# A change to a kernel

A Trainium2 kernel in Tile for eight cores. Each change is traced through the code before it is run; then its result is given, and at the end why.

## The inputs

From the reference program:

~~~python
kernel_name = 'mk_seq_postln_d1_jaxref_r8_536120'
~~~

The reference program's inputs, by name, type and shape, before any split over the cores:

~~~text
L0_attn_x: bfloat16 [1, 1024, 256]
L0_attn_w_aq: bfloat16 [16, 256, 128]
L0_attn_w_ak: bfloat16 [16, 256, 128]
L0_attn_w_av: bfloat16 [16, 256, 128]
L0_attn_w_ao: bfloat16 [16, 128, 256]
L0_ffn_router_w: bfloat16 [16, 256]
L0_ffn_router_bias: bfloat16 [16]
L0_ffn_Wu: bfloat16 [16, 256, 128]
L0_ffn_Wg: bfloat16 [16, 256, 128]
L0_ffn_Wd: bfloat16 [16, 128, 256]
L0_ffn_Su: bfloat16 [1, 256, 256]
L0_ffn_Sg: bfloat16 [1, 256, 256]
L0_ffn_Sd: bfloat16 [1, 256, 256]
~~~

## The kernel

This version passes the check below.

~~~python
import numpy as np
import ml_dtypes
from concourse import mybir
import concourse.bass as bass
BF = mybir.dt.bfloat16
F32 = mybir.dt.float32
F32R = mybir.dt.float32r
AF = mybir.ActivationFunctionType
ALU = mybir.AluOpType
T, M, D, NE = 1024, 256, 128, 16
CORES = ("core_a", "core_b", "hbm")
def input_shard_spec():
    return {
        "L0_attn_w_aq": (CORES, None, None),
        "L0_attn_w_ak": (CORES, None, None),
        "L0_attn_w_av": (CORES, None, None),
    }
def _consts():
    pos = np.arange(T, dtype=np.float32)
    dims = np.arange(D // 2, dtype=np.float32)
    freq = np.power(np.float32(1250.0), -dims / np.float32(D // 2)).astype(np.float32)
    rad = (pos[:, None] * freq[None, :]).astype(np.float32)
    cos = np.cos(rad).T
    sin = np.sin(rad).T
    cs = np.stack([sin, cos], 1).reshape(64, 2, 4, 256).transpose(0, 2, 1, 3).reshape(64, 4 * 512)
    ident = np.eye(128, dtype=np.float32)
    j = np.arange(128)[:, None]
    i = np.arange(128)[None, :]
    mask = np.where(i < j, -1e30, 0.0)
    cs = np.concatenate([cs, cs], 0)
    return np.ascontiguousarray(cs.astype(np.float32)), np.concatenate([ident, mask], 1).astype(ml_dtypes.bfloat16), ident
def kernel(tc, ins, outs):
    nc = tc.nc
    out = outs[0]
    x = ins["L0_attn_x"]
    cs_np, im_np, id_np = _consts()
    cs_d = nc.inline_tensor(cs_np, name="rope_cs")
    im_d = nc.inline_tensor(im_np, name="ident_mask")
    id_d = nc.inline_tensor(id_np, name="ident_f")
    groups = [list(range(8))]
    with (
        tc.sbuf_pool(name="sb", bufs=1) as sb,
        tc.sbuf_pool(name="wk", bufs=2) as wk,
        tc.psum_pool(name="pb", bufs=6) as pb,
        tc.psum_pool(name="po", bufs=2) as po,
    ):
        xs = sb.tile([128, 8, M], BF, name="xs")
        imt = sb.tile([128, 256], BF, name="imt")
        idf = sb.tile([128, 128], F32, name="idf")
        wq = sb.tile([128, 2, 2, 128], BF, name="wq")
        wk_ = sb.tile([128, 2, 2, 128], BF, name="wk_")
        wv = sb.tile([128, 2, 2, 128], BF, name="wv")
        cs = sb.tile([128, 4, 768], F32, name="cs")
        xr = x[0].rearrange("(b p) m -> p b m", p=128)
        def load_cs(eng, u):
            eng.dma_start(out=cs[:, u, 0:512], in_=cs_d[:, u * 512:(u + 1) * 512])
        nc.sync.dma_start(out=xs[:, 0:2], in_=xr[:, 0:2])
        nc.scalar.dma_start(out=imt[:], in_=im_d[:])
        nc.sync.dma_start(out=wk_[:], in_=ins["L0_attn_w_ak"].rearrange("h (p c) d -> p h c d", c=2))
        nc.scalar.dma_start(out=xs[:, 6:8], in_=xr[:, 6:8])
        load_cs(nc.sync, 0)
        nc.scalar.dma_start(out=wq[:], in_=ins["L0_attn_w_aq"].rearrange("h (p c) d -> p h c d", c=2))
        load_cs(nc.sync, 3)
        nc.sync.dma_start(out=xs[:, 2:6], in_=xr[:, 2:6])
        load_cs(nc.sync, 1)
        load_cs(nc.sync, 2)
        nc.sync.dma_start(out=wv[:], in_=ins["L0_attn_w_av"].rearrange("h (p c) d -> p h c d", c=2))
        nc.sync.dma_start(out=idf[:], in_=id_d[:])
        ident = imt[:, 0:128]
        mask = imt[:, 128:256]
        pid = nc.sync.partition_id()
        xo = sb.tile([64, 2, M], BF, name="xo")
        xh = x[0].rearrange("(g t) m -> t g m", g=2)
        nc.sync.dma_start(out=xo[:], in_=xh[bass.ds(pid * 64, 64)])
        wao = sb.tile([128, 16, M], BF, name="wao")
        nc.sync.dma_start(out=wao[:], in_=ins["L0_attn_w_ao"].rearrange("h d m -> d h m"))
        rwT = sb.tile([NE, M], BF, name="rwT")
        nc.sync.dma_start(out=rwT[:], in_=ins["L0_ffn_router_w"][:, :])
        rb = sb.tile([64, NE], BF, name="rb")
        nc.sync.dma_start(out=rb[:], in_=ins["L0_ffn_router_bias"][:].rearrange("(o e) -> o e", o=1).broadcast_to([64, NE]))
        wu = sb.tile([128, NE, 2, 128], BF, name="wu")
        wg = sb.tile([128, NE, 2, 128], BF, name="wg")
        nc.sync.dma_start(out=wu[:], in_=ins["L0_ffn_Wu"].rearrange("e (p c) f -> p e c f", c=2))
        nc.sync.dma_start(out=wg[:], in_=ins["L0_ffn_Wg"].rearrange("e (p c) f -> p e c f", c=2))
        su_w = sb.tile([128, 2, 256], BF, name="su_w")
        sg_w = sb.tile([128, 2, 256], BF, name="sg_w")
        nc.sync.dma_start(out=su_w[:], in_=ins["L0_ffn_Su"][0].rearrange("(p c) f -> p c f", c=2))
        nc.sync.dma_start(out=sg_w[:], in_=ins["L0_ffn_Sg"][0].rearrange("(p c) f -> p c f", c=2))
        wd = sb.tile([128, NE, M], BF, name="wd")
        nc.sync.dma_start(out=wd[:], in_=ins["L0_ffn_Wd"].rearrange("e f m -> f e m"))
        sd_w = sb.tile([128, 2, M], BF, name="sd_w")
        nc.sync.dma_start(out=sd_w[:], in_=ins["L0_ffn_Sd"][0].rearrange("(b f) m -> f b m", b=2))
        xT = sb.tile([128, 2, T], BF, name="xT")
        rot = {nm: sb.tile([128, 2, 2, T], BF, name="rot_" + nm) for nm in "qk"}
        va = sb.tile([128, 8, 2, 258], F32R, name="va")
        one32 = sb.tile([128, 32], F32, name="one32")
        nc.gpsimd.memset(one32[:], 1.0)
        nc.vector.tensor_copy(va[:, :, :, 256:258], one32[:].rearrange("p (b h o) -> p b h o", b=8, h=2))
        pT = sb.tile([128, 20, 2, 256], F32R, name="pT")
        send = [sb.tile([128, 8, 2, 2, 64], BF, name=f"send{g}") for g in range(2)]
        recv = [sb.tile([128, 8, 2, 2, 64], BF, name=f"recv{g}") for g in range(2)]
        w2 = {}
        def w_relayout(nm, w, engs):
            w_r = sb.tile([128, 2, 2, 2, 64], BF, name="w_r" + nm)
            for half in range(2):
                engs[half](w_r[:, :, half], w[:, :, :, half * 64:(half + 1) * 64].rearrange("p h c d -> p c h d"))
            w2[nm] = w_r
        def a_t(u):
            ts = slice(u * 256, (u + 1) * 256)
            tp = po.tile([128, 2, 256], BF, name="tp", tag="o")
            for cc in range(2):
                for b in range(2):
                    nc.tensor.transpose(tp[:, cc, b * 128:(b + 1) * 128], xs[:, u * 2 + b, cc::2], ident)
            (nc.vector.tensor_copy if u == 0 else nc.scalar.copy)(xT[:, :, ts], tp[:])
        fs = {}
        def a_neg(u):
            nc.scalar.mul(cs[:, u, 512:768], cs[:, u, 0:256], -1.0)
        def a_mm(u, nm):
            ts = slice(u * 256, (u + 1) * 256)
            ps = pb.tile([128, 2, 256], F32, name="ps", tag="big")
            for half in range(2):
                for cc in range(2):
                    nc.tensor.matmul(ps[:, half], lhsT=w2[nm][:, cc, half].rearrange("p h d -> p (h d)"),
                                     rhs=xT[:, cc, ts], start=(cc == 0), stop=(cc == 1))
            fs[u, nm, "ps"] = ps
        def a_m(u, nm):
            ps = fs.pop((u, nm, "ps"))
            m = wk.tile([128, 2, 2, 256], F32, name="m", tag="m", bufs=4)
            nc.vector.tensor_mul(m[:, 1], ps[:], cs[:, u, 0:512].rearrange("p (s t) -> p s t", s=2))
            nc.vector.tensor_mul(m[:, 0], ps[:], cs[:, u, 256:768].rearrange("p (s t) -> p s t", s=2))
            f = wk.tile([128, 2, 256], F32, name="f", tag="f", bufs=3)
            (nc.vector if (u, nm) == (3, "q") else nc.gpsimd).tensor_tensor(out=f[:], in0=m[:, :, 0], in1=m[:, :, 1], op=ALU.add)
            fs[u, nm] = f
        def a_hl(u, nm):
            ts = slice(u * 256, (u + 1) * 256)
            f = fs.pop((u, nm))
            nc.scalar.copy(rot[nm][:, 0, :, ts], f[:])
            eng = nc.vector if (u == 3 or nm == "k") else nc.gpsimd
            eng.tensor_tensor(out=rot[nm][:, 1, :, ts], in0=f[:], in1=rot[nm][:, 0, :, ts], op=ALU.subtract)
        def a_v(u):
            ps = po.tile([128, 2, 256], F32, name="vps", tag="o")
            for b in range(2):
                tb = u * 2 + b
                for cc in range(2):
                    nc.tensor.matmul(ps[:, b], lhsT=xT[:, cc, tb * 128:(tb + 1) * 128],
                                     rhs=wv[:, :, cc, :], start=(cc == 0), stop=(cc == 1))
            pv = ps[:].rearrange("p b (h d) -> p b h d", h=2)
            tb = u * 2
            nc.scalar.copy(va[:, tb:tb + 2, :, 0:128], pv)
            fs[u, "v"] = pv
        def a_vl(u):
            tb = u * 2
            pv = fs.pop((u, "v"))
            nc.vector.tensor_sub(va[:, tb:tb + 2, :, 128:256], pv, va[:, tb:tb + 2, :, 0:128])
        def pidx(u, jb):
            return u * (u + 1) + jb
        def s_c(u, jp):
            sp = [pb.tile([128, 2, 256], F32, name=f"sp{h}", tag="big") for h in range(2)]
            diag = jp == u
            for k in range(2):
                jb = 2 * jp + k
                off = max(0, jb - 2 * u) * 128
                js = slice(jb * 128, (jb + 1) * 128)
                isl = slice(u * 256 + off, (u + 1) * 256)
                terms = [(half, kl, ql) for kl, ql in ((0, 0), (1, 0), (0, 1)) for half in range(2)]
                for n, (half, kl, ql) in enumerate(terms):
                    for h in range(2):
                        hp = slice(h * 64, (h + 1) * 64)
                        nc.tensor.matmul(sp[h][:, k, off:256], lhsT=rot["k"][hp, kl, half, js],
                                         rhs=rot["q"][hp, ql, half, isl], start=(n == 0), stop=(n == 5 and not diag))
                if diag:
                    for h in range(2):
                        nc.tensor.matmul(sp[h][:, k, off:off + 128], lhsT=ident, rhs=mask, start=False, stop=True)
            i0 = pidx(u, 2 * jp)
            for h in range(2):
                if not diag:
                    nc.scalar.activation(pT[:, i0:i0 + 2, h], sp[h][:], AF.Exp, scale=1.0 / 128.0)
                else:
                    nc.scalar.activation(pT[:, i0, h], sp[h][:, 0], AF.Exp, scale=1.0 / 128.0)
                    nc.scalar.activation(pT[:, i0 + 1, h, 128:256], sp[h][:, 1, 128:256], AF.Exp, scale=1.0 / 128.0)
        ots, ons = {}, {}
        def o_p(u, n):
            k, h = n // 2, n % 2
            ib = 2 * u + k
            op = pb.tile([128, 258], F32, name="op", tag="big")
            for jb in range(ib + 1):
                nc.tensor.matmul(op[:], lhsT=pT[:, pidx(u, jb), h, k * 128:(k + 1) * 128], rhs=va[:, jb, h, :],
                                 start=(jb == 0), stop=(jb == ib))
            rs = rsa[:, 4 * u + n:4 * u + n + 1]
            nc.vector.reciprocal(rs, op[:, 256:257])
            tl = wk.tile([128, 128], F32, name="tl", tag="tl", bufs=3)
            nc.scalar.activation(tl[:], op[:, 128:256], AF.Copy, scale=rs)
            ons[u, n] = op, rs, tl
        def o_n(u, n):
            op, rs, tl = ons[u, n]
            on = wk.tile([128, 128], F32, name="on", tag="on", bufs=4)
            nc.vector.scalar_tensor_tensor(out=on[:], in0=op[:, 0:128], scalar=rs, in1=tl[:],
                                           op0=ALU.mult, op1=ALU.add)
            ons[u, n] = on
        def o_t(u, n):
            if n == 0:
                ots[u] = po.tile([128, 2, 2, 128], F32, name="ot", tag="o")
            k, h = n // 2, n % 2
            nc.tensor.transpose(ots[u][:, h, k, :], ons.pop((u, n))[:], idf[:])
        def o_e(u):
            ot = ots.pop(u)
            s4 = slice(4 * (u % 2), 4 * (u % 2) + 4)
            hi, lo = (send[u // 2][:, s4, l].rearrange("p s h t -> p h s t") for l in range(2))
            otv = ot[:].rearrange("p h k (s t) -> p h (k s) t", t=64)
            nc.scalar.copy(hi, otv)
            nc.vector.tensor_sub(lo, otv, hi)
        def exchange(g):
            with tc.collective(replica_groups=groups, shared_outs=[recv[g][:]], sems=1) as cc:
                (s0,) = cc.sems
                n = cc.remote_dma_broadcast_einops(recv[g][:].rearrange("p r l h t -> p r (l h t)"),
                                                   send[g][:].rearrange("p s l h t -> p s (l h t)"),
                                                   remote_sem=s0, rearrange="R p S f -> S p R f")
                cc.wait_inc(s0, n, acquire=[recv[g][:]])
        rw = sb.tile([128, 2, NE], F32, name="rw")
        nhalf = sb.tile([64, 1], F32, name="nhalf")
        nc.gpsimd.memset(nhalf[:], -0.5)
        hT = [sb.tile([128, NE + 2, 64], BF, name=f"hT{g}") for g in range(2)]
        every = [sb.tile([64, 8, M + 2], BF, name=f"every{g}") for g in range(2)]
        rsa = sb.tile([128, 16], F32, name="rsa")
        def prep():
            rtp = po.tile([128, 2, NE], BF, name="rtp", tag="o")
            for c in range(2):
                nc.tensor.transpose(rtp[:, c, :], rwT[:, c::2], ident[0:NE, 0:NE])
            nc.vector.tensor_copy(rw[:], rtp[:])
        st = {}
        ones = sb.tile([128, 1], BF, name="ones")
        nc.gpsimd.memset(ones[:], 1.0)
        warm = sb.tile([128, 512], BF, name="warm")
        nc.gpsimd.memset(warm[:], 0.0)
        def spin(n):
            wp = pb.tile([128, 512], F32, name="wp", tag="big")
            for _ in range(n):
                nc.tensor.matmul(wp[:], lhsT=warm[:, 0:128], rhs=warm[:], start=True, stop=True)
        def ln_stats(g, src):
            bs = wk.tile([64, 6], F32, name="bs", tag="bs")
            nc.vector.bn_stats(out=bs[:], in_=src[:].rearrange("p c m -> p (c m)"))
            mv = wk.tile([64, 2], F32, name="mv", tag="mv")
            nc.vector.bn_aggr(out=mv[:], in_=bs[:])
            ve = wk.tile([64, 1], F32, name="ve", tag="ve")
            nc.vector.tensor_scalar(out=ve[:], in0=mv[:, 1:2], scalar1=1e-5, scalar2=None, op0=ALU.add)
            rstd = wk.tile([64, 1], F32, name="rstd", tag="rstd")
            nc.gpsimd.tensor_tensor(out=rstd[:], in0=ve[:], in1=nhalf[:], op=ALU.pow)
            st[g, "mv"], st[g, "rstd"], st[g, "src"] = mv, rstd, src
        def ln_norm(g, dst):
            nc.vector.tensor_scalar(out=dst, in0=st[g, "src"][:], scalar1=st[g, "mv"][:, 0:1], scalar2=st[g, "rstd"][:],
                                    op0=ALU.subtract, op1=ALU.mult)
        def r_mm(g, cc):
            if cc == 0:
                st[g, "rT"] = po.tile([128, 2, 64], F32, name="rT", tag="o")
            rT = st[g, "rT"]
            for c in (cc,):
                nc.tensor.matmul(rT[:, c], lhsT=xo[:, g, c::2], rhs=ident[0:64, 0:64], start=True, stop=False)
                for h in range(16):
                    for l in range(2):
                        nc.tensor.matmul(rT[:, c], lhsT=wao[:, h, c::2], rhs=recv[g][:, h // 2, l, h % 2],
                                         start=False, stop=(l == 1 and h == 15))
            if cc == 1:
                rv = wk.tile([128, 2, 64], F32, name="rv", tag="rv")
                nc.vector.tensor_copy(rv[:], rT[:])
                st[g, "rv"] = rv
        def r_t(g):
            rp = po.tile([64, 2, 128], F32, name="rp", tag="o")
            for c in range(2):
                nc.tensor.transpose(rp[:, c], st[g, "rv"][:, c], idf[:])
            ln_stats(g, rp)
        def x_n(g):
            x1 = wk.tile([64, 2, 128], F32, name="x1", tag="x1")
            ln_norm(g, x1[:])
            st[g, "x1"] = x1
        def x_t(g):
            x1 = st[g, "x1"]
            xp = po.tile([128, 2, 64], F32, name="xp", tag="o")
            for c in range(2):
                nc.tensor.transpose(xp[:, c], x1[:, c], idf[0:64, 0:64])
            x1Tf = wk.tile([128, 2, 64], F32, name="x1Tf", tag="x1Tf", bufs=2)
            nc.vector.tensor_copy(x1Tf[:], xp[:])
            x1T = wk.tile([128, 2, 64], BF, name="x1T", tag="x1T", bufs=2)
            nc.scalar.copy(x1T[:], x1Tf[:])
            st[g, "x1T"], st[g, "x1Tf"] = x1T, x1Tf
        def route(g):
            lg = pb.tile([64, NE], F32, name="lg", tag="big")
            for c in range(2):
                nc.tensor.matmul(lg[:], lhsT=st[g, "x1Tf"][:, c, :], rhs=rw[:, c, :], start=(c == 0), stop=(c == 1))
            lb = wk.tile([64, NE], F32, name="lb", tag="lb")
            nc.vector.tensor_add(lb[:], lg[:], rb[:])
            m8 = wk.tile([64, 8], F32, name="m8", tag="m8")
            nc.vector.max(out=m8[:], in_=lb[:])
            mk = wk.tile([64, NE], F32, name="mk", tag="mk")
            nc.vector.tensor_scalar(out=mk[:], in0=lb[:], scalar1=m8[:, 1:2], scalar2=None, op0=ALU.is_ge)
            ml = wk.tile([64, NE], F32, name="ml", tag="ml")
            ssum = wk.tile([64, 1], F32, name="ssum", tag="ssum")
            nc.vector.scalar_tensor_tensor(out=ml[:], in0=lg[:], scalar=-0.5, in1=mk[:], op0=ALU.mult, op1=ALU.mult, accum_out=ssum[:])
            th = wk.tile([64, NE], F32, name="th", tag="th")
            nc.scalar.activation(th[:], lg[:], AF.Tanh, bias=ssum[:])
            hm = wk.tile([64, NE], F32, name="hm", tag="hm")
            nc.vector.tensor_scalar(out=hm[:], in0=th[:], scalar1=1.0, scalar2=0.5, op0=ALU.add, op1=ALU.mult)
            comb = wk.tile([64, NE], BF, name="comb", tag="comb")
            nc.vector.tensor_mul(comb[:], hm[:], mk[:])
            st[g, "comb"] = comb
        def shared(g):
            x1T = st[g, "x1T"]
            ug = pb.tile([128, 2, 2, 64], F32, name="ug", tag="big")
            for k, w in ((0, su_w), (1, sg_w)):
                for b in range(2):
                    for c in range(2):
                        nc.tensor.matmul(ug[:, k, b], lhsT=w[:, c, b * 128:(b + 1) * 128], rhs=x1T[:, c, :],
                                         start=(c == 0), stop=(c == 1))
            sl = wk.tile([128, 512], BF, name="sl", tag="sl")
            nc.scalar.activation(sl[:, 0:128], ug[:, 0].rearrange("p a b -> p (a b)"), AF.Silu)
            nc.vector.tensor_mul(hT[g][:, NE:NE + 2, :].rearrange("p a b -> p (a b)"), sl[:, 0:128], ug[:, 1].rearrange("p a b -> p (a b)"))
        def up(g, q):
            x1T = st[g, "x1T"]
            for k, w in ((1, wg), (0, wu)):
                ug = pb.tile([128, 512], F32, name="ug", tag="big")
                for e in range(8):
                    for c in range(2):
                        nc.tensor.matmul(ug[:, e * 64:(e + 1) * 64], lhsT=w[:, 8 * q + e, c, :], rhs=x1T[:, c, :],
                                         start=(c == 0), stop=(c == 1))
                st[g, k, q] = ug
        def glu_c(g, q):
            comb = st[g, "comb"]
            cbp = pb.tile([128, 512], F32, name="cbp", tag="big")
            for e in range(8):
                nc.tensor.matmul(cbp[:, e * 64:(e + 1) * 64], lhsT=comb[:, 8 * q + e:8 * q + e + 1].broadcast_to([64, 128]),
                                 rhs=ident[0:64, 0:64], start=True, stop=True)
            cb = wk.tile([128, 512], BF, name="cb", tag="cb")
            nc.scalar.copy(cb[:], cbp[:])
            gc = wk.tile([128, 512], BF, name="gc", tag="gc")
            nc.vector.tensor_mul(gc[:], cb[:], st[g, 1, q][:])
            st[g, "gc", q] = gc
        def glu_s(g, q):
            sl = wk.tile([128, 512], BF, name="sl", tag="sl")
            nc.scalar.activation(sl[:], st[g, 0, q][:], AF.Silu)
            nc.vector.tensor_mul(hT[g][:, 8 * q:8 * q + 8, :].rearrange("p a b -> p (a b)"), st[g, "gc", q][:], sl[:])
        def down(g, part):
            if part == 0:
                st[g, "yT"] = po.tile([128, 2, 64], F32, name="yT", tag="o")
            yT = st[g, "yT"]
            if part < 2:
                items = ([(hT[g][:, NE + b, :], sd_w[:, b]) for b in range(2)] if part == 0 else [])
                items += [(hT[g][:, e, :], wd[:, e]) for e in range(8 * part, 8 * part + 8)]
                for c in range(2):
                    for n, (hh, w) in enumerate(items):
                        nc.tensor.matmul(yT[:, c], lhsT=w[:, c::2], rhs=hh, start=(part == 0 and n == 0 and c == 0),
                                         stop=(part == 1 and n == len(items) - 1 and c == 1))
        def y_t(g):
            yv = wk.tile([128, 2, 64], F32, name="yv", tag="yv")
            nc.vector.tensor_add(yv[:], st[g, "yT"][:], st[g, "x1Tf"][:])
            yp = po.tile([64, 2, 128], F32, name="yp", tag="o")
            for c in range(2):
                nc.tensor.transpose(yp[:, c], yv[:, c], idf[:])
            ln_stats(g, yp)
        def flag():
            le = wk.tile([128, 16], F32, name="le", tag="le")
            nc.vector.tensor_scalar(out=le[:], in0=rsa[:], scalar1=1e25, scalar2=None, op0=ALU.is_le)
            good = wk.tile([128, 1], F32, name="good", tag="good")
            nc.vector.scalar_tensor_tensor(out=le[:], in0=rsa[:], scalar=1e-25, in1=le[:], op0=ALU.is_ge, op1=ALU.mult,
                                           accum_out=good[:])
            bad = wk.tile([128, 1], BF, name="bad", tag="bad")
            nc.vector.tensor_scalar(out=bad[:], in0=good[:], scalar1=-1.0, scalar2=16.0, op0=ALU.mult, op1=ALU.add)
            st["bad"] = bad
        def flag_sum():
            fp = po.tile([64, 1], F32, name="fp", tag="o")
            nc.tensor.matmul(fp[:], lhsT=st["bad"][:].broadcast_to([128, 64]), rhs=ones[:], start=True, stop=True)
            fs_ = sb.tile([64, 2], BF, name="fs_")
            nc.vector.tensor_copy(fs_[:], fp[:].broadcast_to([64, 2]))
            st["fp"] = fs_
        def verdict():
            bi = wk.tile([1, 1], mybir.dt.int32, name="bi", tag="bi")
            nc.vector.reduce_max(out=bi[:], in_=every[1][0:1, :, M], axis=mybir.AxisListType.X)
            return nc.values_load(bi[:], min_val=0, max_val=2048)
        def exact():
            sw = cs[:].rearrange("p u f -> p (u f)")
            for ib in range(8):
                for h in range(2):
                    n = (ib + 1) * 128
                    hp = slice(h * 64, (h + 1) * 64)
                    isl = slice(ib * 128, n)
                    for c0 in range(0, n, 512):
                        w = min(512, n - c0)
                        last = c0 + w == n
                        ps = pb.tile([128, 512], F32, name="xs_ps", tag="big")
                        terms = [(half, kl, ql) for kl, ql in ((0, 0), (1, 0), (0, 1)) for half in range(2)]
                        for i, (half, kl, ql) in enumerate(terms):
                            nc.tensor.matmul(ps[:, 0:w], lhsT=rot["q"][hp, ql, half, isl], rhs=rot["k"][hp, kl, half, c0:c0 + w],
                                             start=(i == 0), stop=(i == 5 and not last))
                        if last:
                            nc.tensor.matmul(ps[:, w - 128:w], lhsT=mask, rhs=ident, start=False, stop=True)
                        nc.vector.tensor_copy(sw[:, c0:c0 + w], ps[:, 0:w])
                    mx = wk.tile([128, 1], F32, name="mx", tag="mx")
                    nc.vector.reduce_max(out=mx[:], in_=sw[:, 0:n], axis=mybir.AxisListType.X)
                    nb = wk.tile([128, 1], F32, name="nb", tag="nb")
                    nc.vector.tensor_scalar(out=nb[:], in0=mx[:], scalar1=-1.0 / 128.0, scalar2=None, op0=ALU.mult)
                    nc.scalar.activation(sw[:, 0:n], sw[:, 0:n], AF.Exp, bias=nb[:], scale=1.0 / 128.0)
                    for jb in range(ib + 1):
                        pp = pb.tile([128, 128], F32, name="pp", tag="big")
                        nc.tensor.transpose(pp[:], sw[:, jb * 128:(jb + 1) * 128], idf[:])
                        nc.vector.tensor_copy(pT[:, pidx(ib // 2, jb), h, (ib % 2) * 128:(ib % 2) * 128 + 128], pp[:])
            for u in (3, 2, 1, 0):
                for n in range(4):
                    o_p(u, n)
                    o_n(u, n)
                    o_t(u, n)
                o_e(u)
            exchange(1)
            exchange(0)
            for g in (1, 0):
                r_mm(g, 0); r_mm(g, 1); r_t(g); x_n(g); x_t(g); route(g); shared(g)
                for q in range(2):
                    up(g, q); glu_c(g, q); glu_s(g, q)
                down(g, 0); down(g, 1); y_t(g); fin(g)
        def fin(g):
            ob = wk.tile([64, M + 2], BF, name="ob", tag="ob")
            ln_norm(g, ob[:, 0:M].rearrange("p (m c) -> p c m", c=2))
            nc.vector.tensor_copy(ob[:, M:M + 2], st["fp"][:])
            with tc.collective(replica_groups=groups, shared_outs=[every[g][:]], sems=1) as cc:
                (s1,) = cc.sems
                n = cc.remote_dma_broadcast_einops(every[g][:], ob[:], remote_sem=s1, repeat="R p f -> S p R f")
                cc.wait_inc(s1, n, acquire=[every[g][:]])
            nc.sync.dma_start(out=out[0, g * 512:(g + 1) * 512].rearrange("(r p) m -> p r m", p=64), in_=every[g][:, :, 0:M])
        with tc.manual_schedule(engines={mybir.EngineType.PE, mybir.EngineType.Activation, mybir.EngineType.DVE}):
            nc.scalar.preload_act_table(AF.Exp)
            a_t(0); w_relayout("k", wk_, [nc.vector.tensor_copy, nc.gpsimd.tensor_copy]); a_t(3); a_neg(0)
            w_relayout("q", wq, [nc.gpsimd.tensor_copy, nc.vector.tensor_copy]); a_neg(3)
            a_mm(0, "k"); a_mm(3, "q"); a_t(1); a_mm(3, "k"); a_t(2); a_mm(1, "k"); a_mm(2, "k"); a_neg(1); a_neg(2)
            a_m(0, "k"); a_m(3, "q"); a_hl(0, "k"); a_hl(3, "q"); a_m(3, "k"); a_m(1, "k"); a_hl(3, "k")
            s_c(3, 0)
            a_mm(2, "q"); a_m(2, "k"); a_hl(1, "k")
            s_c(3, 3)
            a_mm(1, "q"); a_v(0); a_m(2, "q"); a_hl(2, "k")
            s_c(3, 1)
            a_mm(0, "q"); a_v(1); a_vl(0); a_m(1, "q"); a_hl(2, "q")
            s_c(3, 2)
            a_v(2); a_v(3); a_vl(1); a_m(0, "q"); a_vl(2); a_vl(3); a_hl(1, "q")
            s_c(2, 0)
            a_hl(0, "q")
            pieces = [(u, n) for u in (3, 2, 1, 0) for n in range(4)]
            chunks = {0: (2, 1), 1: (2, 2), 4: (1, 0), 6: (1, 1), 8: (0, 0)}
            for i, p in enumerate(pieces):
                o_p(*p)
                if i in chunks:
                    s_c(*chunks[i])
                if i >= 1:
                    o_n(*pieces[i - 1])
                if i >= 2:
                    o_t(*pieces[i - 2])
                    if pieces[i - 2][1] == 3:
                        o_e(pieces[i - 2][0])
                        if pieces[i - 2][0] == 2:
                            prep()
                            exchange(1)
            o_n(0, 3); o_t(0, 2); o_t(0, 3); o_e(0); flag(); exchange(0)
            nc.scalar.preload_act_table(AF.Silu)
            r_mm(1, 0); r_mm(1, 1); spin(2); r_t(1); flag_sum()
            r_mm(0, 0); r_mm(0, 1); spin(2); x_n(1); x_t(1); r_t(0); route(1); shared(1)
            up(1, 0); x_n(0); glu_c(1, 0); up(1, 1); glu_s(1, 0)
            x_t(0); glu_c(1, 1); route(0); glu_s(1, 1); shared(0); down(1, 0)
            up(0, 0); down(1, 1); y_t(1); glu_c(0, 0); up(0, 1); glu_s(0, 0); fin(1); glu_c(0, 1); glu_s(0, 1); down(0, 0); spin(4); down(0, 1)
            y_t(0); fin(0)
            bad = verdict()
        with tc.If(bad > 0, preferred_fallthrough_block=False):
            exact()
~~~

## The check

Each version is built for the chip and then run in the instruction-level simulator with its race detector on. The run must end, and the outputs must be finite and agree with the reference within bounds. A version can fail by a data race, a semaphore race, a deadlock, NaN or inf, wrong values, a read of memory that it has not written, or a refusal by the build. The simulator fills memory that was never written with NaN and refuses most reads of bytes that still belong to an earlier tile. Tile gives a tile its slot at its first write; tiles of one tag take their slots in the order in which the code first writes them, while other ready work may be reordered; a deadlock over slots is found when the kernel is built.

## Change 1, to the kernel above

~~~diff
--- before.py
+++ after.py
@@ -99,12 +99,6 @@
         pT = sb.tile([128, 20, 2, 256], F32R, name="pT")
         send = [sb.tile([128, 8, 2, 2, 64], BF, name=f"send{g}") for g in range(2)]
         recv = [sb.tile([128, 8, 2, 2, 64], BF, name=f"recv{g}") for g in range(2)]
-        w2 = {}
-        def w_relayout(nm, w, engs):
-            w_r = sb.tile([128, 2, 2, 2, 64], BF, name="w_r" + nm)
-            for half in range(2):
-                engs[half](w_r[:, :, half], w[:, :, :, half * 64:(half + 1) * 64].rearrange("p h c d -> p c h d"))
-            w2[nm] = w_r
         def a_t(u):
             ts = slice(u * 256, (u + 1) * 256)
             tp = po.tile([128, 2, 256], BF, name="tp", tag="o")
@@ -120,7 +114,7 @@
             ps = pb.tile([128, 2, 256], F32, name="ps", tag="big")
             for half in range(2):
                 for cc in range(2):
-                    nc.tensor.matmul(ps[:, half], lhsT=w2[nm][:, cc, half].rearrange("p h d -> p (h d)"),
+                    nc.tensor.matmul(ps[:, half], lhsT=(wk_ if nm == "k" else wq)[:, :, cc, half * 64:(half + 1) * 64],
                                      rhs=xT[:, cc, ts], start=(cc == 0), stop=(cc == 1))
             fs[u, nm, "ps"] = ps
         def a_m(u, nm):
@@ -131,11 +125,16 @@
             f = wk.tile([128, 2, 256], F32, name="f", tag="f", bufs=3)
             (nc.vector if (u, nm) == (3, "q") else nc.gpsimd).tensor_tensor(out=f[:], in0=m[:, :, 0], in1=m[:, :, 1], op=ALU.add)
             fs[u, nm] = f
+        def a_h(u, nm):
+            ts = slice(u * 256, (u + 1) * 256)
+            nc.scalar.copy(rot[nm][:, 0, :, ts], fs[u, nm][:])
         def a_hl(u, nm):
+            a_h(u, nm)
+            a_l(u, nm)
+        def a_l(u, nm):
             ts = slice(u * 256, (u + 1) * 256)
             f = fs.pop((u, nm))
-            nc.scalar.copy(rot[nm][:, 0, :, ts], f[:])
-            eng = nc.vector if (u == 3 or nm == "k") else nc.gpsimd
+            eng = nc.vector if (u == 3 or (nm == "k" and u > 0)) else nc.gpsimd
             eng.tensor_tensor(out=rot[nm][:, 1, :, ts], in0=f[:], in1=rot[nm][:, 0, :, ts], op=ALU.subtract)
         def a_v(u):
             ps = po.tile([128, 2, 256], F32, name="vps", tag="o")
@@ -425,10 +424,10 @@
             nc.sync.dma_start(out=out[0, g * 512:(g + 1) * 512].rearrange("(r p) m -> p r m", p=64), in_=every[g][:, :, 0:M])
         with tc.manual_schedule(engines={mybir.EngineType.PE, mybir.EngineType.Activation, mybir.EngineType.DVE}):
             nc.scalar.preload_act_table(AF.Exp)
-            a_t(0); w_relayout("k", wk_, [nc.vector.tensor_copy, nc.gpsimd.tensor_copy]); a_t(3); a_neg(0)
-            w_relayout("q", wq, [nc.gpsimd.tensor_copy, nc.vector.tensor_copy]); a_neg(3)
-            a_mm(0, "k"); a_mm(3, "q"); a_t(1); a_mm(3, "k"); a_t(2); a_mm(1, "k"); a_mm(2, "k"); a_neg(1); a_neg(2)
-            a_m(0, "k"); a_m(3, "q"); a_hl(0, "k"); a_hl(3, "q"); a_m(3, "k"); a_m(1, "k"); a_hl(3, "k")
+            a_t(0); a_t(3); a_neg(0); a_neg(3)
+            a_mm(0, "k"); a_mm(3, "q"); a_t(1); a_mm(3, "k")
+            a_m(0, "k"); a_m(3, "q"); a_h(0, "k"); a_h(3, "q"); a_m(3, "k"); a_l(0, "k"); a_l(3, "q")
+            a_t(2); a_mm(1, "k"); a_neg(1); a_neg(2); a_m(1, "k"); a_hl(3, "k"); a_mm(2, "k")
             s_c(3, 0)
             a_mm(2, "q"); a_m(2, "k"); a_hl(1, "k")
             s_c(3, 3)
~~~

### Trace

1. The diff, in order.
 - `w2`, `w_relayout` and its two tiles `w_rk`, `w_rq` ([128,2,2,2,64] BF, 1024 bytes per partition each) are removed.
 - `a_mm`: `lhsT` becomes `(wk_ if nm == "k" else wq)[:, :, cc, half * 64:(half + 1) * 64]`, a [128,2,64] view of the DMA tiles.
 - `a_hl` is split into `a_h` (ScalarE copy into `rot[nm][:, 0]`) and `a_l` (subtract into `rot[nm][:, 1]`). `f` is popped in `a_l`.
 - Engine choice: `(0,"k")` moves its subtract from VectorE to GpSimd.
 - The opening schedule is reordered. It touches tags "o" (2 slots), "big" (6), "m" (4), "f" (3).

2. Removed names. `w2` was read only in `a_mm`, and `w_relayout` was called only in the two replaced schedule lines. `exact()` reads `rot`, `cs`, `pT`, `va`, `recv` and weights, not `w2`. `a_hl` names `a_l`, which is defined after it but before any call, so the closure resolves. SBUF use falls by 2048 bytes per partition.

3. Does the new `lhsT` give the same columns? `wk_` is [p, h, c, d] with strides 512, 256, 128, 1 elements per row of 512. Slice `[:, :, cc, half*64:...]` has free steps [256,2],[1,64], so column `h*64 + t` is `w[p, h, cc, half*64 + t]`. The old tile held `w_r[p, c, half, h, t] = w[p, h, c, half*64 + t]`, viewed as `p (h d)`, which is also column `h*64 + t`. For half=1, cc=1 the start is 192 and the second run starts at 448, ending at 511, inside the row. Output partition `h*64+t` is unchanged, so `hp` in `s_c` still selects a head.

4. Is that operand legal for TensorE? It has 128 columns, BF16, in SBUF, and dim 0 is the partition. The Trainium skill's SBUF page says later dims are element steps along the partition; 256 fits 16 bits and the access stays in its row. The element count is 2*64 = 128, matching the 128 output partitions of `ps[:, half]`. What the skill does not say is whether the builder takes a stationary operand with two free dims unflattened. The kernel uses a strided one (`wao[:, h, c::2]`) and a two-free-dim moving one (`wv[:, :, cc, :]` against a 256-wide output), which shows counting by elements for the moving side only. The printed old line flattened, so a small build risk remains open here.

5. Who writes `wk_` and `wq` before the PE reads? `nc.sync.dma_start(out=wk_[:], ...)` and `nc.scalar.dma_start(out=wq[:], ...)` write them whole. PE now waits on those DMAs directly; Tile tracks the read after write on the tiles themselves. Nothing writes them later.

6. The "o" slots. First writes: tp(0) slot 0, tp(3) slot 1, tp(1), tp(2), then `vps`. tp(1) needs tp(0) read by `nc.vector.tensor_copy`, the first VectorE instruction of the manual order. tp(2) needs a slot from tp(3) or tp(1), both read by ScalarE copies placed before `a_h(0,"k")`. So PE at `a_t(2)` waits only for earlier work. tp(1), on PE before `a_mm(3,"k")`, waits for the `xs[:, 2:6]` DMA, which depends on no compute.

7. The "big" slots. Order is (0,k), (3,q), (3,k), (1,k), (2,k), then two `sp` of `s_c(3,0)`: seven tiles in six slots. The seventh needs (0,k) released, whose readers are the two multiplies of `a_m(0,"k")`, early on VectorE. The next, `a_mm(2,"q")`, can take (3,q)'s slot, read in `a_m(3,"q")`. `sp` of `s_c(3,3)` can take the slots of (3,k) and (1,k), read in `a_m(3,"k")` and `a_m(1,"k")`, both before that point in VectorE order. `a_m(2,"k")` reads (2,k) after `s_c(3,0)` is issued; no slot is needed from it by then.

8. The "f" slots: could `a_h` holding `f` longer block? First writes go f(0,k), f(3,q), f(3,k), f(1,k): the fourth needs one of the first three free. The readers of f(0,k) are `a_h(0,"k")` on ScalarE and `a_l(0,"k")` on GpSimd, both written before `a_m(1,"k")`. GpSimd sequence: add (0,k), add (3,k), subtract (0,k), add (1,k). The subtract needs `rot["k"][:,0,:,0:256]` from ScalarE, which needs only add (0,k). If GpSimd considers add (1,k) earlier, it can take f(3,q)'s slot, since `a_m(1,"k")` follows `a_l(3,"q")` in VectorE order. For the fifth, (2,k), f(3,q) is read by `a_h(3,"q")` and VectorE `a_l(3,"q")`, earlier. For the sixth, (2,q), f(3,k) is finished after `a_hl(3,"k")`, earlier. For the seventh, (1,q), f(1,k) is finished in `a_hl(1,"k")` after `s_c(3,0)`. No back edge.

9. The "m" slots: (0,k), (3,q), (3,k), (1,k) fill four. (2,k) can take the slot of m(0,k), freed by GpSimd's first add. Fine.

10. Cross-engine cycle through the moved lines? ScalarE order: tp(3) copy, neg 0, neg 3, tp(1) copy, `a_h(0,k)`, `a_h(3,q)`, tp(2) copy, neg 1, neg 2, hi of (3,k). `a_h(0,k)` waits on GpSimd add (0,k), which waits on VectorE `a_m(0,k)`, on PE `a_mm(0,k)`, on tp(0) and its VectorE copy, plus neg 0. `a_h(3,q)` waits on the VectorE add of (3,q), which follows `a_m(3,q)`; that needs neg 3 and tp(3), both earlier. VectorE then runs `a_m(3,k)`, lo of (3,q), `a_m(1,k)`, lo of (3,k). `a_m(1,k)` waits on PE `a_mm(1,k)`, on the tp(1) ScalarE copy and neg 1. PE reaches `a_mm(1,k)` after `a_t(2)`, closed in step 6. Every arrow points backward in program order.

11. Order of reads against writes. `a_neg(1); a_neg(2)` precede `a_m(1,"k")` and `a_m(2,"k")`, so `cs[:, u, 512:768]` is written in time. `a_mm(2,"k")` follows `a_t(2)`, so xT 512:768 exists. `s_c(3,0)` reads rot k 0:256, parts 0 and 1: `a_h(0,k)` and `a_l(0,k)`, both earlier; rot q 768:1024 from `a_h(3,q)`, `a_l(3,q)`. `s_c(3,3)` reads k 768:1024 from `a_hl(3,"k")`. `a_h` uses `fs[u, nm]` without pop and `a_l` pops once; no key is missing.

12. The GpSimd subtract: `f` F32 SBUF, `rot` BF SBUF, output `rot` BF. GpSimd cannot touch PSUM, by the Trainium skill, and none of these is PSUM. The same form already serves `q` for u<3. f is written by GpSimd and read by it on the same partitions, with Tile's tracked dependence. Values are identical up to an elementwise FP32 subtract.

13. PSUM bits in `a_mm`: `half` 0 completes its two matmuls before `half` 1 issues `start=True` in the same 2 KiB bank. The skill says the clear affects bits, not data, so half 0 survives.

14. Weighing. Data, slots, order and engines close. The riskiest new access is the unflattened stationary view; its 128 in-row columns match the output, and only an unseen builder shape check could object. A pass is forecast, with build refusal as the leading alternative.

Verdict before the run: it passes the check (chance of passing: 86 in 100).

### Result

The version was refused by the build.

~~~text
AssertionError: matmul: the stationary operand (lhsT) lowers to [[512, 128], [256, 2], [1, 64]], which must be a [K, M] pattern with exactly one free dimension (got 3 dims including the partition dim); slice or rearrange lhsT so its free dims merge (the compiler back end: "RHS AP can only have one free dimension")
~~~

## Trying a fix

Step 4 left this open and the build decides it. The lowered operand [[512, 128], [256, 2], [1, 64]] is the new `lhsT` in `a_mm`: 128 partitions with row 512, heads stepping 2*128 = 256, and 64 columns of one half. Since 256 is not 64, the two free dims cannot merge, so no rearrange of this slice helps. The removed `w_relayout` had put the heads 64 apart, giving one run of 128. The repair must supply that adjacency without the copies, so the loads write it. Each tile becomes [128, 4, 2, 64], indexed by 2*cc + half, head and column, filled by one DMA per head. Two 64-column matmuls would also serve, but would double the matmuls and introduce column tiles. `wv` is a moving operand and stays.

~~~diff
--- before.py
+++ after.py
@@ -48,6 +48,6 @@
         imt = sb.tile([128, 256], BF, name="imt")
         idf = sb.tile([128, 128], F32, name="idf")
-        wq = sb.tile([128, 2, 2, 128], BF, name="wq")
-        wk_ = sb.tile([128, 2, 2, 128], BF, name="wk_")
+        wq = sb.tile([128, 4, 2, 64], BF, name="wq")
+        wk_ = sb.tile([128, 4, 2, 64], BF, name="wk_")
         wv = sb.tile([128, 2, 2, 128], BF, name="wv")
         cs = sb.tile([128, 4, 768], F32, name="cs")
@@ -57,8 +57,10 @@
         nc.sync.dma_start(out=xs[:, 0:2], in_=xr[:, 0:2])
         nc.scalar.dma_start(out=imt[:], in_=im_d[:])
-        nc.sync.dma_start(out=wk_[:], in_=ins["L0_attn_w_ak"].rearrange("h (p c) d -> p h c d", c=2))
+        for h in range(2):
+            nc.sync.dma_start(out=wk_[:, :, h], in_=ins["L0_attn_w_ak"][h].rearrange("(p c) (s t) -> p (c s) t", c=2, s=2))
         nc.scalar.dma_start(out=xs[:, 6:8], in_=xr[:, 6:8])
         load_cs(nc.sync, 0)
-        nc.scalar.dma_start(out=wq[:], in_=ins["L0_attn_w_aq"].rearrange("h (p c) d -> p h c d", c=2))
+        for h in range(2):
+            nc.scalar.dma_start(out=wq[:, :, h], in_=ins["L0_attn_w_aq"][h].rearrange("(p c) (s t) -> p (c s) t", c=2, s=2))
         load_cs(nc.sync, 3)
         nc.sync.dma_start(out=xs[:, 2:6], in_=xr[:, 2:6])
@@ -115,5 +117,5 @@
             for half in range(2):
                 for cc in range(2):
-                    nc.tensor.matmul(ps[:, half], lhsT=(wk_ if nm == "k" else wq)[:, :, cc, half * 64:(half + 1) * 64],
+                    nc.tensor.matmul(ps[:, half], lhsT=(wk_ if nm == "k" else wq)[:, 2 * cc + half].rearrange("p h d -> p (h d)"),
                                      rhs=xT[:, cc, ts], start=(cc == 0), stop=(cc == 1))
             fs[u, nm, "ps"] = ps
~~~

The stationary slice is now 128 adjacent elements in a row of 512, so it lowers to one free dim, and column h*64 + t keeps its weight. Each tile stays at 1024 bytes per partition. The source dims c and s have steps 128 and 64 and merge. The two extra DMAs write disjoint bytes, which Tile tracks. The remaining risks are a refusal of the new DMA view and a scheduling fault in the reordered opening; both look small. Chance of passing: 88 in 100.

The patched version passed the check.

The run confirms that the per-head loads and the merged slice satisfy the build, and that the rest of change 1 passes with them; the patched version was not run on a chip. The patch cures the fault for the check. No copy returns and no part of the change is lost; the cost is one more DMA per weight, and the loads of `wk_` and `wq` now write runs of 64 elements (128 bytes) where the old ones could move 256 adjacent elements (512 bytes). That 64-column matmuls "would also serve" was not tried.

## Why change 1 failed

The rule that decides the case is in the message: `lhsT` must have exactly one free dimension after lowering. Two free dims such as [256, 2] and [1, 64] merge only if the outer step equals the inner step times the inner count. The total of 128 columns is right but does not satisfy this rule. Before the change, `w_relayout` stored each half in the order p, c, half, h, d, so the `.rearrange("p h d -> p (h d)")` in `a_mm` gave one run.

On a chip. The build refuses this version, so no program exists and nothing reaches a chip.

The trace in hindsight. Step 4 posed the question whether a stationary operand "with two free dims unflattened" is accepted, then left it as a "small build risk", and step 14 weighed it as an "unseen builder shape check". It counted columns, 2*64 = 128, where the number of dims after merging was the test. Step 3 had already written down the deciding strides, [256,2],[1,64].

Step 4's comparisons did not bear on the question: `wao[:, h, c::2]` has one strided free dim, and `wv[:, :, cc, :]` is a moving operand. The removed code was the printed clue: `w_relayout` spent two tiles and four copies to make h and d adjacent, and the old `lhsT` then flattened them. Other stationary operands, such as `xT[:, cc, tb * 128:(tb + 1) * 128]` and `w[:, c::2]`, have one free dim each. This was strong evidence rather than proof.

The refused build did not test the slots and the order. The patched version keeps the reordered opening and passed, which agrees with the conclusions of steps 6 to 11.

To carry over. When a change gives a matmul's `lhsT` a new view, for instance by deleting a relayout copy and feeding it from the original tile, write out the operand's [step, count] pairs and check that the free dims merge into one (outer step equal to inner step times inner count); a correct column total is not enough.
